# A change to a kernel

A Trainium2 kernel in raw Bass for eight cores. Each change is traced through the code before it is run; then its result is given, and at the end why.

## The inputs

The reference program's inputs, by name, type and shape, before any split over the cores:

~~~text
x: float32 [1, 16, 2048, 2048]
L0_conv_w: float32 [1, 16, 16]
L0_conv_qw1: float32 [1, 2048, 1, 2, 16]
L0_conv_qw2: float32 [1, 2048, 1, 2, 16]
L0_conv_kw1: float32 [1, 2048, 1, 2, 16]
L0_conv_kw2: float32 [1, 2048, 1, 2, 16]
L0_conv_qdd: float32 [1, 2048, 1, 16]
L0_conv_kdd: float32 [1, 2048, 1, 16]
L1_conv_qw1: float32 [1, 2048, 1, 2, 16]
L1_conv_qw2: float32 [1, 2048, 1, 2, 16]
L1_conv_kw1: float32 [1, 2048, 1, 2, 16]
L1_conv_kw2: float32 [1, 2048, 1, 2, 16]
L1_conv_qdd: float32 [1, 2048, 1, 16]
L1_conv_kdd: float32 [1, 2048, 1, 16]
L1_conv_w: float32 [1, 16, 16]
~~~

## The kernel

This version passes the check below.

~~~python
from contextlib import ExitStack
import concourse.bass as bass
from concourse import mybir
ALU = mybir.AluOpType
ACT = mybir.ActivationFunctionType
AX = mybir.AxisListType
F32 = mybir.dt.float32
P = 128
LAYERS = 2
RANK = 2
CORES = 8
TB = 128
SB = 2
MATS = TB
BATCHES = TB // MATS
PIECES = 1
SIDE = 128
PAIRS = SIDE // SB
GROUP = 8
GROUPS = SIDE // GROUP
GROUP_PAIRS = GROUP // SB
SLOTS = 4
ROUND = GROUP * SLOTS
ROUNDS = SIDE // ROUND
RINGS = 2
STAGES = 8
AHEAD = STAGES - RINGS
FIRSTS = RANK + 1
DEPTH = 3
WARMUPS = 9
PARTS = 2
PHASES = (("k", 0), ("q", 0), ("q", 1), ("k", 1))
def build(nc, x, base, q_factors, k_factors, out):
    STRIPS, HALVES = x.shape[:2]
    M = base.shape[2]
    FACTORS = FIRSTS + RANK * M
    E = P // M
    BLOCKS = STRIPS // PAIRS
    TILES = [(h, bl) for h in range(HALVES) for bl in range(BLOCKS)]
    STEPS = [(tile, p, r) for tile in range(len(TILES)) for p in range(len(PHASES)) for r in range(ROUNDS)]
    assert x.shape[2] == 1 and TB == SIDE
    def table_of(step):
        tile, p, r = STEPS[step]
        kind, layer = PHASES[p]
        return kind, layer, TILES[tile][kind == "k"], r
    first_step = {}
    for step in range(len(STEPS)):
        first_step.setdefault(table_of(step), step)
    fresh = [step for step in range(len(STEPS)) if first_step[table_of(step)] == step]
    again = [step for step in range(len(STEPS)) if step not in fresh]
    whole, early, late = range(ROUND), range(ROUND // 2), range(ROUND // 2, ROUND)
    dve_steps = (1, 3)
    items = {"dve": [(0, early)] + [(step, whole) for step in dve_steps]}
    items["pool"] = [(0, late)] + [(step, whole) for step in fresh if step and step not in dve_steps]
    with ExitStack() as ctx:
        def sb(name, shape):
            return ctx.enter_context(nc.sbuf_tensor(name, shape, F32))
        def sem(name):
            return ctx.enter_context(nc.semaphore(name))
        tiles_sb = [sb(f"tile{h}", [P, PAIRS, SIDE, SB]) for h in range(2)]
        ring = sb("ring", [P, RINGS, ROUND, M, E])
        table = sb("table", [P, STAGES, ROUND, M])
        ident = sb("ident", [P, P])
        same_e = sb("same_e", [P, E])
        same_m = sb("same_m", [P, M])
        base_sb = sb("base_sb", [P, LAYERS, M])
        warm = sb("warm", [P, 1])
        factors = {b: sb(f"{b}_factors", [P, DEPTH, ROUND, FACTORS]) for b in items}
        diags = {b: sb(f"{b}_diag", [P, ROUND, M]) for b in items}
        tables = nc.dram_tensor("tables", [len(fresh), P, ROUND, M], F32).ap()
        prod = ctx.enter_context(nc.psum_tensor("prod", [P, SLOTS, GROUP, P], F32))
        base_loaded = sem("base_loaded")
        x_loaded = [sem(f"x_loaded{c}") for c in range(GROUPS)]
        stored = [sem(f"stored{c}") for c in range(GROUPS)]
        factors_loaded = {b: [sem(f"{b}_factors_loaded{i}") for i in range(DEPTH)] for b in items}
        ident_zero = sem("ident_zero")
        ident_ready = sem("ident_ready")
        masks_ready = sem("masks_ready")
        base_ready = sem("base_ready")
        warmed = sem("warmed")
        multiplied_out = {b: sem(f"{b}_multiplied_out") for b in items}
        summed = {b: sem(f"{b}_summed") for b in items}
        built = {b: sem(f"{b}_built") for b in items}
        saved = [sem(f"saved{i}") for i in range(STAGES)]
        reloaded = [sem(f"reloaded{i}") for i in range(STAGES)]
        filled = {b: [sem(f"{b}_filled{i}") for i in range(RINGS)] for b in ("dve", "act")}
        first_filled = {b: sem(f"{b}_first_filled") for b in filled}
        multiplied = sem("multiplied")
        act_evac = sem("act_evac")
        dve_evac = sem("dve_evac")
        part_multiplied = sem("part_multiplied")
        part_added = sem("part_added")
        def group(tile, p, b):
            return (tile * len(PHASES) + p) * GROUPS + b
        def evacuated(tile, p, b):
            return (act_evac, dve_evac)[p % 2], (tile * 2 + p // 2) * GROUPS + b + 1
        own_es = {"dve": range(E // 2), "act": range(E // 2, E)}
        def wait_filled(eng, step):
            for b in ("dve", "act"):
                eng.wait_ge(filled[b][step % RINGS], step // RINGS + 1)
        def built_by(step, those):
            b = "dve" if (step, those) in items["dve"] else "pool"
            return built[b], items[b].index((step, those)) + 1
        def slot_count(some, step):
            return sum(s % STAGES == step % STAGES and s <= step for s in some)
        def saved_by(step):
            return saved[step % STAGES], slot_count(fresh, step) * 16
        def make(eng, b, i):
            step, those = items[b][i]
            kind, layer = table_of(step)[:2]
            count = len(those)
            sums = sum(2 if table_of(o)[0] == "q" else 1 for o, _ in items[b][:i])
            entries, diag = table[:, step % STAGES, those.start:those.stop, :], diags[b][:, :count, :]
            factor = factors[b][:, i % DEPTH, :count, :]
            first = factor[:, :, :RANK].rearrange("p r (f o) -> p r f o", o=1).broadcast_to([P, count, RANK, M])
            of_diag = factor[:, :, RANK:FIRSTS].broadcast_to([P, count, M])
            second = factor[:, :, FIRSTS:].rearrange("p r (f n) -> p r f n", f=RANK)
            eng.wait_ge(factors_loaded[b][i % DEPTH], (i // DEPTH + 1) * 16)
            if i:
                eng.wait_ge(built[b], i)
            eng.tensor_tensor(diag, same_m[:, :].rearrange("p (o n) -> p o n", o=1).broadcast_to([P, count, M]),
                              of_diag, ALU.mult).then_inc(multiplied_out[b], 1)
            eng.tensor_tensor(second, second, first, ALU.mult).then_inc(multiplied_out[b], 1)
            if kind == "q":
                eng.wait_ge(base_ready, 1)
                eng.wait_ge(multiplied_out[b], i * 2 + 1)
                eng.tensor_tensor(diag, diag, base_sb[:, layer, :].rearrange("p (o n) -> p o n", o=1).broadcast_to(
                    [P, count, M]), ALU.add).then_inc(summed[b], 1)
                sums += 1
            if step >= STAGES:
                wait_filled(eng, step - STAGES)
                if step - STAGES in fresh:
                    eng.wait_ge(*saved_by(step - STAGES))
            eng.wait_ge(multiplied_out[b], i * 2 + 2)
            eng.tensor_tensor(entries, second[:, :, 0, :], second[:, :, 1, :], ALU.add).then_inc(summed[b], 1)
            eng.wait_ge(summed[b], sums + 1)
            eng.tensor_tensor(entries, entries, diag, ALU.add).then_inc(built[b], 1)
        def ready_to_spread(eng, step, those):
            if step >= RINGS:
                tile, p, r = STEPS[step - RINGS]
                eng.wait_ge(multiplied, group(tile, p, r * SLOTS + SLOTS - 1) + 1)
            if step in fresh:
                eng.wait_ge(*built_by(step, those))
            else:
                eng.wait_ge(reloaded[step % STAGES], slot_count(again, step) * 16)
        def to_spread(step, those, e):
            return (ring[:, step % RINGS, those.start:those.stop, :, e],
                    table[:, step % STAGES, those.start:those.stop, :])
        def tile_of(tile, p, b):
            kind, layer = PHASES[p]
            buf = tiles_sb[(tile + 1 - layer) % 2]
            if kind == "k":
                return buf[:, b * GROUP_PAIRS:(b + 1) * GROUP_PAIRS, :, :]
            return buf[:, :, b * GROUP:(b + 1) * GROUP, :]
        def products(p, b):
            v = prod[:, b % SLOTS, :, :]
            if PHASES[p][0] == "k":
                return v.rearrange("p (a w) t -> p a t w", w=SB)
            return v.rearrange("p t (a w) -> p a t w", w=SB)
        part_pairs = GROUP_PAIRS // PARTS
        def in_parts(tile, p, b):
            return group(tile, p, b) >= group(len(TILES), 0, 0) - SLOTS
        def parts_of(b):
            first = (b - (GROUPS - SLOTS)) * PARTS + 1
            return [(first + i, slice(i * part_pairs, (i + 1) * part_pairs)) for i in range(PARTS)]
        block = ctx.enter_context(nc.Block())
        @block.sync
        def _(sp):
            def strips(of, tile, those):
                h, bl = TILES[tile]
                first = bl * PAIRS
                return of[first + those.start:first + those.stop, h, 0, :, :, :].rearrange("a p t w -> p a t w")
            def load_x(tile, c):
                those = slice(c * GROUP_PAIRS, (c + 1) * GROUP_PAIRS)
                sp.dma_start(tiles_sb[tile % 2][:, those, :, :], strips(x, tile, those)).then_inc(x_loaded[c], 16)
            def store(tile, c):
                first = c * GROUP_PAIRS
                if not in_parts(tile, 3, c):
                    sp.wait_ge(*evacuated(tile, 3, c))
                    sp.dma_start(strips(out, tile, slice(first, first + GROUP_PAIRS)), tile_of(tile, 3, c)
                                 ).then_inc(stored[c], 16)
                    return
                for n, part in parts_of(c):
                    sp.wait_ge(part_added, n)
                    sp.dma_start(strips(out, tile, slice(first + part.start, first + part.stop)),
                                 tile_of(tile, 3, c)[:, part, :, :]).then_inc(stored[c], 16)
            def load_factors(b, i):
                step, those = items[b][i]
                kind, layer, which, r = table_of(step)
                if i >= DEPTH:
                    sp.wait_ge(built[b], i - DEPTH + 1)
                dst = factors[b][:, i % DEPTH, :len(those), :].rearrange("p r f -> p (r f)")
                first = r * ROUND + those.start
                if kind == "q":
                    src = q_factors[layer, which, 0][:, first * FACTORS:(first + len(those)) * FACTORS]
                else:
                    first = (which * SIDE + first) // SB
                    src = k_factors[layer, first:first + len(those) // SB, 0, :, :].rearrange("a p f -> p a f")
                    dst = dst.rearrange("p (a f) -> p a f", f=SB * FACTORS)
                sp.dma_start(dst, src).then_inc(factors_loaded[b][i % DEPTH], 16)
            def save(step):
                for those in (early, late) if step == 0 else (whole,):
                    sp.wait_ge(*built_by(step, those))
                sp.dma_start(tables[fresh.index(step)], table[:, step % STAGES, :, :]
                             ).then_inc(saved[step % STAGES], 16)
            def reload(step):
                wait_filled(sp, step - STAGES)
                if step - STAGES in fresh:
                    sp.wait_ge(*saved_by(step - STAGES))
                origin = first_step[table_of(step)]
                sp.wait_ge(*saved_by(origin))
                sp.dma_start(table[:, step % STAGES, :, :], tables[fresh.index(origin)]
                             ).then_inc(reloaded[step % STAGES], 16)
            load_factors("dve", 0)
            load_factors("pool", 0)
            load_x(0, 0)
            load_factors("dve", 1)
            load_x(0, 1)
            load_factors("pool", 1)
            load_x(0, 2)
            sp.dma_start(base_sb[:, :, :], base.rearrange("l p n -> p l n")).then_inc(base_loaded, 16)
            load_x(0, 3)
            load_factors("dve", 2)
            load_x(0, 4)
            load_factors("pool", 2)
            for c in range(5, 9):
                load_x(0, c)
            load_factors("pool", 3)
            for c in range(9, GROUPS):
                load_x(0, c)
            for step, (tile, p, r) in enumerate(STEPS):
                if step in fresh:
                    save(step)
                later = step + AHEAD
                if later in again:
                    reload(later)
                elif (later, whole) in items["pool"] and items["pool"].index((later, whole)) > DEPTH:
                    load_factors("pool", items["pool"].index((later, whole)))
                if p == 3:
                    for c in range(r * SLOTS, (r + 1) * SLOTS):
                        if tile + 1 < len(TILES):
                            sp.wait_ge(multiplied, group(tile, p, c) + 1)
                            load_x(tile + 1, c)
                        store(tile, c)
            for c in range(GROUPS):
                sp.wait_ge(stored[c], (len(TILES) + (PARTS - 1) * in_parts(len(TILES) - 1, 3, c)) * 16)
        @block.gpsimd
        def _(pool):
            pool.memset(ident[:, :], 0.0).then_inc(ident_zero, 1)
            pool.wait_ge(ident_zero, 1)
            pool.affine_select(out=ident[:, :], in_=ident[:, :], compare_op=ALU.not_equal, fill=1.0,
                               base=0, pattern=[[-1, P]], channel_multiplier=1).then_inc(ident_ready, 1)
            pool.wait_ge(masks_ready, 2)
            for i in range(len(items["pool"])):
                make(pool, "pool", i)
        @block.vector
        def _(dve):
            def spread(step, those, es):
                ready_to_spread(dve, step, those)
                for e in es:
                    dst, src = to_spread(step, those, e)
                    last = dve.tensor_scalar(dst, src, same_e[:, e:e + 1], None, ALU.mult)
                last.then_inc(first_filled["dve"] if those == early else filled["dve"][step % RINGS], 1)
            def evacuate(tile, p, b):
                there = tile_of(tile, p, b)
                if in_parts(tile, p, b):
                    for n, part in parts_of(b):
                        dve.wait_ge(part_multiplied, n)
                        dve.tensor_tensor(there[:, part, :, :], products(p, b)[:, part, :, :], there[:, part, :, :],
                                          ALU.add).then_inc(part_added, 1)
                    return
                dve.wait_ge(multiplied, group(tile, p, b) + 1)
                dve.tensor_tensor(there, products(p, b), there, ALU.add).then_inc(dve_evac, 1)
            dve.wait_ge(ident_ready, 1)
            dve.tensor_reduce(same_m[:, :], ident[:, :].rearrange("p (m e) -> p m e", e=E), AX.X, ALU.add
                              ).then_inc(masks_ready, 1)
            dve.tensor_reduce(same_e[:, :], ident[:, :].rearrange("p (m e) -> p e m", e=E), AX.X, ALU.add
                              ).then_inc(masks_ready, 1)
            dve.wait_ge(masks_ready, 2)
            make(dve, "dve", 0)
            spread(0, early, own_es["dve"])
            spread(0, late, own_es["dve"])
            for step, (tile, p, r) in enumerate(STEPS):
                if step + 1 in dve_steps:
                    make(dve, "dve", dve_steps.index(step + 1) + 1)
                if step + 1 < len(STEPS):
                    spread(step + 1, whole, own_es["dve"])
                if step == 0:
                    dve.wait_ge(base_loaded, 16)
                    dve.tensor_tensor(base_sb[:, :, :], base_sb[:, :, :],
                                      same_m[:, :].rearrange("p (o n) -> p o n", o=1).broadcast_to([P, LAYERS, M]),
                                      ALU.add).then_inc(base_ready, 1)
                if p % 2:
                    if r == 0:
                        dve.wait_ge(*evacuated(tile, p - 1, GROUPS - 1))
                    for s in range(SLOTS):
                        evacuate(tile, p, r * SLOTS + s)
        @block.scalar
        def _(act):
            def spread(step, those, es):
                ready_to_spread(act, step, those)
                for e in es:
                    dst, src = to_spread(step, those, e)
                    last = act.activation(dst, src, ACT.Copy, scale=same_e[:, e:e + 1])
                last.then_inc(first_filled["act"] if those == early else filled["act"][step % RINGS], 1)
            def evacuate(tile, p, b):
                if p == 0 and tile:
                    act.wait_ge(stored[b], tile * 16)
                act.wait_ge(multiplied, group(tile, p, b) + 1)
                act.activation(tile_of(tile, p, b), products(p, b), ACT.Copy).then_inc(act_evac, 1)
            act.wait_ge(masks_ready, 2)
            act.activation(warm[:, :], same_e[:, :1], ACT.Copy).then_inc(warmed, 1)
            act.wait_ge(warmed, 1)
            spread(0, early, own_es["act"])
            spread(0, late, own_es["act"])
            for step, (tile, p, r) in enumerate(STEPS):
                if step + 1 < len(STEPS):
                    spread(step + 1, whole, own_es["act"])
                if p % 2 == 0:
                    for s in range(SLOTS):
                        evacuate(tile, p, r * SLOTS + s)
        @block.tensor
        def _(pe):
            pe.wait_ge(ident_ready, 1)
            for j in range(WARMUPS):
                pe.matmul(prod[:, SLOTS - 1, j % GROUP, :], ident[:, :], ident[:, :], start=True, stop=True)
            for step, (tile, p, r) in enumerate(STEPS):
                kind, layer = PHASES[p]
                src = tiles_sb[(tile + layer) % 2]
                for s in range(SLOTS):
                    b = r * SLOTS + s
                    g = group(tile, p, b)
                    if step == 0 and s == 0:
                        pe.wait_ge(first_filled["dve"], 1)
                        pe.wait_ge(first_filled["act"], 1)
                    elif s == 0 or (step == 0 and s * GROUP == late.start):
                        wait_filled(pe, step)
                    if g >= SLOTS:
                        pe.wait_ge(*evacuated(*divmod((g - SLOTS) // GROUPS, len(PHASES)), (g - SLOTS) % GROUPS))
                    if p == 0:
                        pe.wait_ge(x_loaded[b], tile * 16 + 16)
                    if p == 2:
                        pe.wait_ge(*evacuated(tile, 1, b))
                    for j in range(GROUP):
                        at = b * GROUP + j
                        cols = src[:, at // SB, :, at % SB] if kind == "k" else src[:, :, at, :]
                        last = pe.matmul(prod[:, s, j, :], ring[:, step % RINGS, s * GROUP + j, :, :].rearrange(
                            "p n e -> p (n e)"), cols, start=True, stop=True)
                        if in_parts(tile, p, b) and (j + 1) % (part_pairs * SB) == 0:
                            last.then_inc(part_multiplied, 1)
                    if not in_parts(tile, p, b):
                        last.then_inc(multiplied, 1)
def kernel(**inputs):
    import numpy as np
    import concourse.bacc as bacc
    from concourse.bass_utils import run_bass_kernel_spmd
    _, M, T, S = inputs["x"].shape
    E = P // M
    HALVES = T // E // TB
    STRIPS = S // CORES // SB
    arrays = [{} for _ in range(CORES)]
    nc = bacc.Bacc("TRN2", target_bir_lowering=False, num_devices=1)
    def dram(name, every):
        for core, a in enumerate(every):
            arrays[core][name] = a
        return nc.dram_tensor(name, every[0].shape, F32, kind="ExternalInput").ap()
    def layers(part):
        return np.stack([np.asarray(inputs[f"L{l}_conv_{part}"]) for l in range(LAYERS)]).squeeze()
    def own(a):
        return [np.ascontiguousarray(c) for c in a]
    xs = np.asarray(inputs["x"]).reshape(M, E, HALVES, BATCHES, MATS, CORES, STRIPS, SB)
    x = dram("x_tiles", own(xs.transpose(5, 6, 2, 3, 0, 1, 4, 7).reshape(CORES, STRIPS, HALVES, BATCHES, P, MATS, SB)))
    base = dram("base", [np.repeat(layers("w"), E, axis=1)] * CORES)
    def factors(kind):
        first = np.concatenate([layers(kind + "w1"), layers(kind + "dd")[:, :, None]], axis=2)
        second = layers(kind + "w2")
        first = first.transpose(3, 0, 1, 2)
        second = np.broadcast_to(second.reshape(1, *second.shape[:2], RANK * M), (*first.shape[:3], RANK * M))
        return np.concatenate([first, second], axis=3)
    q = factors("q").reshape(M, LAYERS, E, HALVES, PIECES, -1).transpose(1, 3, 4, 0, 2, 5)
    q_factors = dram("q_factors", [np.ascontiguousarray(q).reshape(LAYERS, HALVES, PIECES, P, -1)] * CORES)
    k = factors("k").reshape(M, LAYERS, CORES, STRIPS, PIECES, -1).transpose(2, 1, 3, 4, 0, 5)
    k_factors = dram("k_factors", own(np.repeat(k, E, axis=4)))
    out = nc.dram_tensor("out_tiles", x.shape, F32, kind="ExternalOutput").ap()
    build(nc, x, base, q_factors, k_factors, out)
    r = run_bass_kernel_spmd(nc, arrays, core_ids=list(range(CORES)))
    ys = np.stack([r.results[c]["out_tiles"] for c in range(CORES)])
    ys = ys.reshape(CORES, STRIPS, HALVES, BATCHES, M, E, MATS, SB).transpose(4, 5, 2, 3, 6, 0, 1, 7)
    return np.ascontiguousarray(ys).reshape(1, M, T, S)
~~~

## The check

Each version is built for the chip and then run in the instruction-level simulator with its race detector on. The run must end, and the outputs must be finite and agree with the reference within bounds. A version can fail by a data race, a semaphore race, a deadlock, NaN or inf, wrong values, a read of memory that it has not written, or a refusal by the build. The simulator fills memory that was never written with NaN and refuses most reads of bytes that still belong to an earlier tile.

## Change 1, to the kernel above

~~~diff
--- before.py
+++ after.py
@@ -19,14 +19,15 @@
 GROUP = 8
 GROUPS = SIDE // GROUP
 GROUP_PAIRS = GROUP // SB
-SLOTS = 4
-ROUND = GROUP * SLOTS
-ROUNDS = SIDE // ROUND
+STEP = 32
+STEP_GROUPS = STEP // GROUP
+STEP_PAIRS = STEP // SB
+ROUNDS = SIDE // STEP
+SLOTS = 3
 RINGS = 2
-STAGES = 8
-AHEAD = STAGES - RINGS
+K_SLOTS = 4
 FIRSTS = RANK + 1
-DEPTH = 3
+DEPTHS = {"dve": 2, "pool": 3}
 WARMUPS = 9
 PARTS = 2
 PHASES = (("k", 0), ("q", 0), ("q", 1), ("k", 1))
@@ -36,43 +37,54 @@
     FACTORS = FIRSTS + RANK * M
     E = P // M
     BLOCKS = STRIPS // PAIRS
+    PIECE = SIDE // E
+    PIECE_PAIRS = PIECE // SB
     TILES = [(h, bl) for h in range(HALVES) for bl in range(BLOCKS)]
     STEPS = [(tile, p, r) for tile in range(len(TILES)) for p in range(len(PHASES)) for r in range(ROUNDS)]
-    assert x.shape[2] == 1 and TB == SIDE
-    def table_of(step):
-        tile, p, r = STEPS[step]
-        kind, layer = PHASES[p]
-        return kind, layer, TILES[tile][kind == "k"], r
-    first_step = {}
-    for step in range(len(STEPS)):
-        first_step.setdefault(table_of(step), step)
-    fresh = [step for step in range(len(STEPS)) if first_step[table_of(step)] == step]
-    again = [step for step in range(len(STEPS)) if step not in fresh]
-    whole, early, late = range(ROUND), range(ROUND // 2), range(ROUND // 2, ROUND)
-    dve_steps = (1, 3)
-    items = {"dve": [(0, early)] + [(step, whole) for step in dve_steps]}
-    items["pool"] = [(0, late)] + [(step, whole) for step in fresh if step and step not in dve_steps]
+    K_STEPS = [step for step, (_, p, _) in enumerate(STEPS) if PHASES[p][0] == "k"]
+    assert x.shape[2] == 1 and TB == SIDE and STEP % PIECE == 0
+    early, late = range(STEP // 2), range(STEP // 2, STEP)
+    items = {
+        "dve": [("first", early)] + [("piece", (layer, bl)) for layer, bl in ((0, 0), (1, 0), (0, 1), (1, 1))],
+        "pool": [("first", late)] + [("rows", (h, layer, r)) for h in range(HALVES) for layer in range(LAYERS)
+                                     for r in range(ROUNDS)],
+    }
+    def chunks_of(step):
+        if step == 0:
+            return [("dve", range(0, 1)), ("act", range(1, 2)), ("dve", range(2, 3)), ("act", range(3, 4))]
+        tile, p, _ = STEPS[step - 1]
+        if p % 2 == 0:
+            return [("dve", range(0, 2)), ("dve", range(2, 4))]
+        if tile < BLOCKS:
+            return [("act", range(0, 3)), ("dve", range(3, 4))]
+        return [("act", range(0, 2)), ("pool", range(2, 3)), ("dve", range(3, 4))]
     with ExitStack() as ctx:
         def sb(name, shape):
             return ctx.enter_context(nc.sbuf_tensor(name, shape, F32))
         def sem(name):
             return ctx.enter_context(nc.semaphore(name))
         tiles_sb = [sb(f"tile{h}", [P, PAIRS, SIDE, SB]) for h in range(2)]
-        ring = sb("ring", [P, RINGS, ROUND, M, E])
-        table = sb("table", [P, STAGES, ROUND, M])
+        ring = sb("ring", [P, RINGS, STEP, M, E])
+        q_table = sb("q_table", [P, LAYERS, ROUNDS, STEP, M])
+        k_table = sb("k_table", [P, K_SLOTS, STEP, M])
+        pieces = sb("pieces", [P, 2, PIECE, M])
         ident = sb("ident", [P, P])
         same_e = sb("same_e", [P, E])
         same_m = sb("same_m", [P, M])
+        same_m_of_piece = sb("same_m_of_piece", [P, M])
         base_sb = sb("base_sb", [P, LAYERS, M])
         warm = sb("warm", [P, 1])
-        factors = {b: sb(f"{b}_factors", [P, DEPTH, ROUND, FACTORS]) for b in items}
-        diags = {b: sb(f"{b}_diag", [P, ROUND, M]) for b in items}
-        tables = nc.dram_tensor("tables", [len(fresh), P, ROUND, M], F32).ap()
+        largest = {"dve": PIECE, "pool": STEP}
+        factors = {b: sb(f"{b}_factors", [P, DEPTHS[b], largest[b], FACTORS]) for b in items}
+        diags = {b: sb(f"{b}_diag", [P, largest[b], M]) for b in items}
+        columns = nc.dram_tensor("columns", [LAYERS, BLOCKS, E, M, PIECE * M], F32).ap()
         prod = ctx.enter_context(nc.psum_tensor("prod", [P, SLOTS, GROUP, P], F32))
+        mask = ctx.enter_context(nc.psum_tensor("mask", [P, E], F32))
+        idle = ctx.enter_context(nc.psum_tensor("idle", [P, P], F32))
         base_loaded = sem("base_loaded")
         x_loaded = [sem(f"x_loaded{c}") for c in range(GROUPS)]
         stored = [sem(f"stored{c}") for c in range(GROUPS)]
-        factors_loaded = {b: [sem(f"{b}_factors_loaded{i}") for i in range(DEPTH)] for b in items}
+        factors_loaded = {b: [sem(f"{b}_factors_loaded{i}") for i in range(DEPTHS[b])] for b in items}
         ident_zero = sem("ident_zero")
         ident_ready = sem("ident_ready")
         masks_ready = sem("masks_ready")
@@ -81,10 +93,9 @@
         multiplied_out = {b: sem(f"{b}_multiplied_out") for b in items}
         summed = {b: sem(f"{b}_summed") for b in items}
         built = {b: sem(f"{b}_built") for b in items}
-        saved = [sem(f"saved{i}") for i in range(STAGES)]
-        reloaded = [sem(f"reloaded{i}") for i in range(STAGES)]
-        filled = {b: [sem(f"{b}_filled{i}") for i in range(RINGS)] for b in ("dve", "act")}
-        first_filled = {b: sem(f"{b}_first_filled") for b in filled}
+        saved = [sem(f"saved{i}") for i in range(LAYERS * BLOCKS)]
+        k_loaded = [sem(f"k_loaded{i}") for i in range(K_SLOTS)]
+        filled = {b: [sem(f"{b}_filled{i}") for i in range(RINGS)] for b in ("dve", "act", "pool")}
         multiplied = sem("multiplied")
         act_evac = sem("act_evac")
         dve_evac = sem("dve_evac")
@@ -94,66 +105,93 @@
             return (tile * len(PHASES) + p) * GROUPS + b
         def evacuated(tile, p, b):
             return (act_evac, dve_evac)[p % 2], (tile * 2 + p // 2) * GROUPS + b + 1
-        own_es = {"dve": range(E // 2), "act": range(E // 2, E)}
-        def wait_filled(eng, step):
-            for b in ("dve", "act"):
-                eng.wait_ge(filled[b][step % RINGS], step // RINGS + 1)
-        def built_by(step, those):
-            b = "dve" if (step, those) in items["dve"] else "pool"
-            return built[b], items[b].index((step, those)) + 1
-        def slot_count(some, step):
-            return sum(s % STAGES == step % STAGES and s <= step for s in some)
-        def saved_by(step):
-            return saved[step % STAGES], slot_count(fresh, step) * 16
+        def filled_by(step, slot):
+            b = next(b for b, slots in chunks_of(step) if slot in slots)
+            before = sum(o == b for s in range(step % RINGS, step, RINGS) for o, _ in chunks_of(s))
+            those = [slots for o, slots in chunks_of(step) if o == b]
+            return filled[b][step % RINGS], before + next(i for i, slots in enumerate(those) if slot in slots) + 1
+        def wait_spread(eng, step):
+            for _, slots in chunks_of(step):
+                eng.wait_ge(*filled_by(step, slots[0]))
+        def built_by(b, kind, what):
+            return built[b], items[b].index((kind, what)) + 1
+        def k_slot(step):
+            return K_STEPS.index(step) % K_SLOTS
+        def k_loads(step):
+            return K_STEPS.index(step) // K_SLOTS + (k_slot(step) > 0)
+        def table_of(step):
+            tile, p, r = STEPS[step]
+            kind, layer = PHASES[p]
+            return k_table[:, k_slot(step), :, :] if kind == "k" else q_table[:, layer, r, :, :]
+        def factor_dmas(b, i):
+            return E if items[b][i][0] == "piece" else 1
+        def factors_there(b, i):
+            depth = DEPTHS[b]
+            return factors_loaded[b][i % depth], sum(factor_dmas(b, o) for o in range(i % depth, i + 1, depth)) * 16
         def make(eng, b, i):
-            step, those = items[b][i]
-            kind, layer = table_of(step)[:2]
-            count = len(those)
-            sums = sum(2 if table_of(o)[0] == "q" else 1 for o, _ in items[b][:i])
-            entries, diag = table[:, step % STAGES, those.start:those.stop, :], diags[b][:, :count, :]
-            factor = factors[b][:, i % DEPTH, :count, :]
+            kind, what = items[b][i]
+            count = {"first": STEP // 2, "piece": PIECE, "rows": STEP}[kind]
+            sums = sum(2 if o == "rows" else 1 for o, _ in items[b][:i])
+            diag, factor = diags[b][:, :count, :], factors[b][:, i % DEPTHS[b], :count, :]
             first = factor[:, :, :RANK].rearrange("p r (f o) -> p r f o", o=1).broadcast_to([P, count, RANK, M])
             of_diag = factor[:, :, RANK:FIRSTS].broadcast_to([P, count, M])
             second = factor[:, :, FIRSTS:].rearrange("p r (f n) -> p r f n", f=RANK)
-            eng.wait_ge(factors_loaded[b][i % DEPTH], (i // DEPTH + 1) * 16)
+            same = same_m_of_piece if kind == "piece" else same_m
+            if kind == "first":
+                entries = k_table[:, 0, what.start:what.stop, :]
+            elif kind == "piece":
+                entries = pieces[:, i % 2, :, :]
+            else:
+                h, layer, r = what
+                entries = q_table[:, layer, r, :, :]
+            eng.wait_ge(*factors_there(b, i))
             if i:
                 eng.wait_ge(built[b], i)
-            eng.tensor_tensor(diag, same_m[:, :].rearrange("p (o n) -> p o n", o=1).broadcast_to([P, count, M]),
+            eng.tensor_tensor(diag, same[:, :].rearrange("p (o n) -> p o n", o=1).broadcast_to([P, count, M]),
                               of_diag, ALU.mult).then_inc(multiplied_out[b], 1)
             eng.tensor_tensor(second, second, first, ALU.mult).then_inc(multiplied_out[b], 1)
-            if kind == "q":
+            if kind == "piece" and i > 2:
+                eng.wait_ge(saved[i - 3], 16)
+            if kind == "rows":
                 eng.wait_ge(base_ready, 1)
                 eng.wait_ge(multiplied_out[b], i * 2 + 1)
                 eng.tensor_tensor(diag, diag, base_sb[:, layer, :].rearrange("p (o n) -> p o n", o=1).broadcast_to(
                     [P, count, M]), ALU.add).then_inc(summed[b], 1)
                 sums += 1
-            if step >= STAGES:
-                wait_filled(eng, step - STAGES)
-                if step - STAGES in fresh:
-                    eng.wait_ge(*saved_by(step - STAGES))
+                if h:
+                    wait_spread(eng, STEPS.index((h * BLOCKS - 1, PHASES.index(("q", layer)), r)))
             eng.wait_ge(multiplied_out[b], i * 2 + 2)
             eng.tensor_tensor(entries, second[:, :, 0, :], second[:, :, 1, :], ALU.add).then_inc(summed[b], 1)
             eng.wait_ge(summed[b], sums + 1)
             eng.tensor_tensor(entries, entries, diag, ALU.add).then_inc(built[b], 1)
-        def ready_to_spread(eng, step, those):
+        def ready_to_spread(eng, step, slots):
+            tile, p, r = STEPS[step]
             if step >= RINGS:
-                tile, p, r = STEPS[step - RINGS]
-                eng.wait_ge(multiplied, group(tile, p, r * SLOTS + SLOTS - 1) + 1)
-            if step in fresh:
-                eng.wait_ge(*built_by(step, those))
+                before = STEPS[step - RINGS]
+                eng.wait_ge(multiplied, group(*before[:2], before[2] * STEP_GROUPS + slots[-1]) + 1)
+            if step == 0:
+                eng.wait_ge(built["dve" if slots[-1] * GROUP < late.start else "pool"], 1)
+            elif PHASES[p][0] == "k":
+                eng.wait_ge(k_loaded[k_slot(step)], k_loads(step) * 32)
             else:
-                eng.wait_ge(reloaded[step % STAGES], slot_count(again, step) * 16)
-        def to_spread(step, those, e):
-            return (ring[:, step % RINGS, those.start:those.stop, :, e],
-                    table[:, step % STAGES, those.start:those.stop, :])
+                eng.wait_ge(*built_by("pool", "rows", (TILES[tile][0], PHASES[p][1], r)))
+        def matrices(slots):
+            return slice(slots.start * GROUP, slots.stop * GROUP)
+        def spread_e(step, slots, e):
+            return ring[:, step % RINGS, matrices(slots), :, e], table_of(step)[:, matrices(slots), :]
+        def spread_all(step, slots, of_e):
+            shape = [P, len(slots) * GROUP, M, E]
+            return (ring[:, step % RINGS, matrices(slots), :, :],
+                    table_of(step)[:, matrices(slots), :].rearrange("p j (n o) -> p j n o", o=1).broadcast_to(shape),
+                    of_e[:, :].rearrange("p (a b e) -> p a b e", a=1, b=1).broadcast_to(shape), ALU.mult)
         def tile_of(tile, p, b):
             kind, layer = PHASES[p]
             buf = tiles_sb[(tile + 1 - layer) % 2]
             if kind == "k":
                 return buf[:, b * GROUP_PAIRS:(b + 1) * GROUP_PAIRS, :, :]
             return buf[:, :, b * GROUP:(b + 1) * GROUP, :]
-        def products(p, b):
-            v = prod[:, b % SLOTS, :, :]
+        def products(tile, p, b):
+            v = prod[:, group(tile, p, b) % SLOTS, :, :]
             if PHASES[p][0] == "k":
                 return v.rearrange("p (a w) t -> p a t w", w=SB)
             return v.rearrange("p t (a w) -> p a t w", w=SB)
@@ -164,6 +202,27 @@
             first = (b - (GROUPS - SLOTS)) * PARTS + 1
             return [(first + i, slice(i * part_pairs, (i + 1) * part_pairs)) for i in range(PARTS)]
         block = ctx.enter_context(nc.Block())
+        def load_factors(eng, b, i):
+            kind, what = items[b][i]
+            if i >= DEPTHS[b]:
+                eng.wait_ge(built[b], i - DEPTHS[b] + 1)
+            there, loaded = factors[b][:, i % DEPTHS[b], :, :], factors_loaded[b][i % DEPTHS[b]]
+            if kind == "rows":
+                h, layer, r = what
+                eng.dma_start(there.rearrange("p r f -> p (r f)"),
+                              q_factors[layer, h, 0][:, r * STEP * FACTORS:(r + 1) * STEP * FACTORS]
+                              ).then_inc(loaded, 16)
+            elif kind == "first":
+                eng.dma_start(there[:, :len(what), :].rearrange("p (a w) f -> p a (w f)", w=SB),
+                              k_factors[0, what.start // SB:what.stop // SB, 0, :, :].rearrange("a p f -> p a f")
+                              ).then_inc(loaded, 16)
+            else:
+                layer, bl = what
+                for share in range(E):
+                    first = bl * PAIRS + share * PIECE_PAIRS
+                    some = k_factors[layer, first:first + PIECE_PAIRS, 0, :, :].rearrange("a (m e) f -> e m a f", e=E)
+                    eng.dma_start(there[share * M:(share + 1) * M, :, :].rearrange("p (a w) f -> p a (w f)", w=SB),
+                                  some[0]).then_inc(loaded, 16)
         @block.sync
         def _(sp):
             def strips(of, tile, those):
@@ -184,60 +243,60 @@
                     sp.wait_ge(part_added, n)
                     sp.dma_start(strips(out, tile, slice(first + part.start, first + part.stop)),
                                  tile_of(tile, 3, c)[:, part, :, :]).then_inc(stored[c], 16)
-            def load_factors(b, i):
-                step, those = items[b][i]
-                kind, layer, which, r = table_of(step)
-                if i >= DEPTH:
-                    sp.wait_ge(built[b], i - DEPTH + 1)
-                dst = factors[b][:, i % DEPTH, :len(those), :].rearrange("p r f -> p (r f)")
-                first = r * ROUND + those.start
-                if kind == "q":
-                    src = q_factors[layer, which, 0][:, first * FACTORS:(first + len(those)) * FACTORS]
-                else:
-                    first = (which * SIDE + first) // SB
-                    src = k_factors[layer, first:first + len(those) // SB, 0, :, :].rearrange("a p f -> p a f")
-                    dst = dst.rearrange("p (a f) -> p a f", f=SB * FACTORS)
-                sp.dma_start(dst, src).then_inc(factors_loaded[b][i % DEPTH], 16)
-            def save(step):
-                for those in (early, late) if step == 0 else (whole,):
-                    sp.wait_ge(*built_by(step, those))
-                sp.dma_start(tables[fresh.index(step)], table[:, step % STAGES, :, :]
-                             ).then_inc(saved[step % STAGES], 16)
-            def reload(step):
-                wait_filled(sp, step - STAGES)
-                if step - STAGES in fresh:
-                    sp.wait_ge(*saved_by(step - STAGES))
-                origin = first_step[table_of(step)]
-                sp.wait_ge(*saved_by(origin))
-                sp.dma_start(table[:, step % STAGES, :, :], tables[fresh.index(origin)]
-                             ).then_inc(reloaded[step % STAGES], 16)
-            load_factors("dve", 0)
-            load_factors("pool", 0)
+            def save(n):
+                layer, bl = items["dve"][n + 1][1]
+                sp.wait_ge(built["dve"], n + 2)
+                sp.dma_start(columns[layer, bl].rearrange("e m f -> (e m) f"),
+                             pieces[:, (n + 1) % 2, :, :].rearrange("p r n -> p (r n)")).then_inc(saved[n], 16)
+            def load_columns(i):
+                step = K_STEPS[i]
+                tile, p, r = STEPS[step]
+                what = PHASES[p][1], TILES[tile][1]
+                if i >= K_SLOTS:
+                    wait_spread(sp, K_STEPS[i - K_SLOTS])
+                sp.wait_ge(saved[items["dve"].index(("piece", what)) - 1], 16)
+                for half in range(STEP // PIECE):
+                    some = columns[what[0], what[1], r * (STEP // PIECE) + half]
+                    sp.dma_start(k_table[:, i % K_SLOTS, half * PIECE:(half + 1) * PIECE, :].rearrange("p r n -> p (r n)"),
+                                 some.rearrange("m (o f) -> m o f", o=1).broadcast_to([M, E, PIECE * M])
+                                 ).then_inc(k_loaded[i % K_SLOTS], 16)
+            load_factors(sp, "dve", 0)
+            load_factors(sp, "pool", 0)
             load_x(0, 0)
-            load_factors("dve", 1)
             load_x(0, 1)
-            load_factors("pool", 1)
-            load_x(0, 2)
+            load_factors(sp, "pool", 1)
             sp.dma_start(base_sb[:, :, :], base.rearrange("l p n -> p l n")).then_inc(base_loaded, 16)
-            load_x(0, 3)
-            load_factors("dve", 2)
-            load_x(0, 4)
-            load_factors("pool", 2)
-            for c in range(5, 9):
+            for c in range(2, 5):
                 load_x(0, c)
-            load_factors("pool", 3)
-            for c in range(9, GROUPS):
+            save(0)
+            for i in range(1, K_SLOTS):
+                load_columns(i)
+            load_x(0, 5)
+            load_x(0, 6)
+            load_factors(sp, "pool", 2)
+            for c in range(7, 12):
                 load_x(0, c)
+            load_factors(sp, "pool", 3)
+            for c in range(12, GROUPS):
+                load_x(0, c)
+            load_factors(sp, "dve", 2)
+            for i in range(4, 1 + LAYERS * ROUNDS):
+                load_factors(sp, "pool", i)
+            save(1)
+            for i in range(K_SLOTS, 2 * K_SLOTS):
+                load_columns(i)
+            for n in range(2, LAYERS * BLOCKS):
+                load_factors(sp, "dve", n + 1)
+                save(n)
             for step, (tile, p, r) in enumerate(STEPS):
-                if step in fresh:
-                    save(step)
-                later = step + AHEAD
-                if later in again:
-                    reload(later)
-                elif (later, whole) in items["pool"] and items["pool"].index((later, whole)) > DEPTH:
-                    load_factors("pool", items["pool"].index((later, whole)))
+                if step in K_STEPS:
+                    i = K_STEPS.index(step) + K_SLOTS
+                    if 2 * K_SLOTS <= i < len(K_STEPS):
+                        load_columns(i)
+                if p in (1, 2) and tile % BLOCKS == BLOCKS - 1 and tile + 1 < len(TILES):
+                    load_factors(sp, "pool", 1 + TILES[tile + 1][0] * LAYERS * ROUNDS + (p - 1) * ROUNDS + r)
                 if p == 3:
-                    for c in range(r * SLOTS, (r + 1) * SLOTS):
+                    for c in range(r * STEP_GROUPS, (r + 1) * STEP_GROUPS):
                         if tile + 1 < len(TILES):
                             sp.wait_ge(multiplied, group(tile, p, c) + 1)
                             load_x(tile + 1, c)
@@ -250,91 +309,100 @@
             pool.wait_ge(ident_zero, 1)
             pool.affine_select(out=ident[:, :], in_=ident[:, :], compare_op=ALU.not_equal, fill=1.0,
                                base=0, pattern=[[-1, P]], channel_multiplier=1).then_inc(ident_ready, 1)
-            pool.wait_ge(masks_ready, 2)
+            pool.wait_ge(masks_ready, 4)
             for i in range(len(items["pool"])):
                 make(pool, "pool", i)
+            for step in range(1, len(STEPS)):
+                for b, slots in chunks_of(step):
+                    if b == "pool":
+                        ready_to_spread(pool, step, slots)
+                        pool.tensor_tensor(*spread_all(step, slots, same_e)).then_inc(filled["pool"][step % RINGS], 1)
         @block.vector
         def _(dve):
-            def spread(step, those, es):
-                ready_to_spread(dve, step, those)
-                for e in es:
-                    dst, src = to_spread(step, those, e)
-                    last = dve.tensor_scalar(dst, src, same_e[:, e:e + 1], None, ALU.mult)
-                last.then_inc(first_filled["dve"] if those == early else filled["dve"][step % RINGS], 1)
+            def spread(step, at=None):
+                for i, (b, slots) in enumerate(chunks_of(step)):
+                    if b == "dve" and at in (None, i):
+                        ready_to_spread(dve, step, slots)
+                        dve.tensor_tensor(*spread_all(step, slots, mask)).then_inc(filled["dve"][step % RINGS], 1)
             def evacuate(tile, p, b):
                 there = tile_of(tile, p, b)
                 if in_parts(tile, p, b):
                     for n, part in parts_of(b):
                         dve.wait_ge(part_multiplied, n)
-                        dve.tensor_tensor(there[:, part, :, :], products(p, b)[:, part, :, :], there[:, part, :, :],
-                                          ALU.add).then_inc(part_added, 1)
+                        dve.tensor_tensor(there[:, part, :, :], products(tile, p, b)[:, part, :, :],
+                                          there[:, part, :, :], ALU.add).then_inc(part_added, 1)
                     return
                 dve.wait_ge(multiplied, group(tile, p, b) + 1)
-                dve.tensor_tensor(there, products(p, b), there, ALU.add).then_inc(dve_evac, 1)
+                dve.tensor_tensor(there, products(tile, p, b), there, ALU.add).then_inc(dve_evac, 1)
             dve.wait_ge(ident_ready, 1)
             dve.tensor_reduce(same_m[:, :], ident[:, :].rearrange("p (m e) -> p m e", e=E), AX.X, ALU.add
                               ).then_inc(masks_ready, 1)
             dve.tensor_reduce(same_e[:, :], ident[:, :].rearrange("p (m e) -> p e m", e=E), AX.X, ALU.add
                               ).then_inc(masks_ready, 1)
-            dve.wait_ge(masks_ready, 2)
+            dve.tensor_reduce(mask[:, :], ident[:, :].rearrange("p (m e) -> p e m", e=E), AX.X, ALU.add
+                              ).then_inc(masks_ready, 1)
+            dve.tensor_reduce(same_m_of_piece[:, :], ident[:, :].rearrange("p (e m) -> p m e", e=E), AX.X, ALU.add
+                              ).then_inc(masks_ready, 1)
+            dve.wait_ge(masks_ready, 4)
             make(dve, "dve", 0)
-            spread(0, early, own_es["dve"])
-            spread(0, late, own_es["dve"])
+            spread(0, at=0)
+            make(dve, "dve", 1)
+            spread(0, at=2)
+            dve.wait_ge(base_loaded, 16)
+            dve.tensor_tensor(base_sb[:, :, :], base_sb[:, :, :],
+                              same_m[:, :].rearrange("p (o n) -> p o n", o=1).broadcast_to([P, LAYERS, M]),
+                              ALU.add).then_inc(base_ready, 1)
             for step, (tile, p, r) in enumerate(STEPS):
-                if step + 1 in dve_steps:
-                    make(dve, "dve", dve_steps.index(step + 1) + 1)
-                if step + 1 < len(STEPS):
-                    spread(step + 1, whole, own_es["dve"])
-                if step == 0:
-                    dve.wait_ge(base_loaded, 16)
-                    dve.tensor_tensor(base_sb[:, :, :], base_sb[:, :, :],
-                                      same_m[:, :].rearrange("p (o n) -> p o n", o=1).broadcast_to([P, LAYERS, M]),
-                                      ALU.add).then_inc(base_ready, 1)
-                if p % 2:
-                    if r == 0:
-                        dve.wait_ge(*evacuated(tile, p - 1, GROUPS - 1))
-                    for s in range(SLOTS):
-                        evacuate(tile, p, r * SLOTS + s)
+                if p % 2 == 0:
+                    spread(step + 1)
+                    if (tile, p) == (0, 2) and r < LAYERS * BLOCKS - 1:
+                        make(dve, "dve", r + 2)
+                    continue
+                if r == 0:
+                    dve.wait_ge(*evacuated(tile, p - 1, GROUPS - 1))
+                for s in range(STEP_GROUPS):
+                    evacuate(tile, p, r * STEP_GROUPS + s)
+                    if s == 1 and step + 1 < len(STEPS):
+                        spread(step + 1)
         @block.scalar
         def _(act):
-            def spread(step, those, es):
-                ready_to_spread(act, step, those)
-                for e in es:
-                    dst, src = to_spread(step, those, e)
-                    last = act.activation(dst, src, ACT.Copy, scale=same_e[:, e:e + 1])
-                last.then_inc(first_filled["act"] if those == early else filled["act"][step % RINGS], 1)
+            def spread(step, at=None):
+                for i, (b, slots) in enumerate(chunks_of(step)):
+                    if b == "act" and at in (None, i):
+                        ready_to_spread(act, step, slots)
+                        for e in range(E):
+                            dst, src = spread_e(step, slots, e)
+                            last = act.activation(dst, src, ACT.Copy, scale=same_e[:, e:e + 1])
+                        last.then_inc(filled["act"][step % RINGS], 1)
             def evacuate(tile, p, b):
                 if p == 0 and tile:
                     act.wait_ge(stored[b], tile * 16)
                 act.wait_ge(multiplied, group(tile, p, b) + 1)
-                act.activation(tile_of(tile, p, b), products(p, b), ACT.Copy).then_inc(act_evac, 1)
-            act.wait_ge(masks_ready, 2)
+                act.activation(tile_of(tile, p, b), products(tile, p, b), ACT.Copy).then_inc(act_evac, 1)
+            load_factors(act, "dve", 1)
+            act.wait_ge(masks_ready, 4)
             act.activation(warm[:, :], same_e[:, :1], ACT.Copy).then_inc(warmed, 1)
             act.wait_ge(warmed, 1)
-            spread(0, early, own_es["act"])
-            spread(0, late, own_es["act"])
+            spread(0)
             for step, (tile, p, r) in enumerate(STEPS):
-                if step + 1 < len(STEPS):
-                    spread(step + 1, whole, own_es["act"])
                 if p % 2 == 0:
-                    for s in range(SLOTS):
-                        evacuate(tile, p, r * SLOTS + s)
+                    for s in range(STEP_GROUPS):
+                        evacuate(tile, p, r * STEP_GROUPS + s)
+                elif step + 1 < len(STEPS):
+                    spread(step + 1)
         @block.tensor
         def _(pe):
             pe.wait_ge(ident_ready, 1)
             for j in range(WARMUPS):
-                pe.matmul(prod[:, SLOTS - 1, j % GROUP, :], ident[:, :], ident[:, :], start=True, stop=True)
+                pe.matmul(idle[:, :], ident[:, :], ident[:, :], start=True, stop=True)
             for step, (tile, p, r) in enumerate(STEPS):
                 kind, layer = PHASES[p]
                 src = tiles_sb[(tile + layer) % 2]
-                for s in range(SLOTS):
-                    b = r * SLOTS + s
+                for s in range(STEP_GROUPS):
+                    b = r * STEP_GROUPS + s
                     g = group(tile, p, b)
-                    if step == 0 and s == 0:
-                        pe.wait_ge(first_filled["dve"], 1)
-                        pe.wait_ge(first_filled["act"], 1)
-                    elif s == 0 or (step == 0 and s * GROUP == late.start):
-                        wait_filled(pe, step)
+                    if s in [slots[0] for _, slots in chunks_of(step)]:
+                        pe.wait_ge(*filled_by(step, s))
                     if g >= SLOTS:
                         pe.wait_ge(*evacuated(*divmod((g - SLOTS) // GROUPS, len(PHASES)), (g - SLOTS) % GROUPS))
                     if p == 0:
@@ -344,7 +412,7 @@
                     for j in range(GROUP):
                         at = b * GROUP + j
                         cols = src[:, at // SB, :, at % SB] if kind == "k" else src[:, :, at, :]
-                        last = pe.matmul(prod[:, s, j, :], ring[:, step % RINGS, s * GROUP + j, :, :].rearrange(
+                        last = pe.matmul(prod[:, g % SLOTS, j, :], ring[:, step % RINGS, s * GROUP + j, :, :].rearrange(
                             "p n e -> p (n e)"), cols, start=True, stop=True)
                         if in_parts(tile, p, b) and (j + 1) % (part_pairs * SB) == 0:
                             last.then_inc(part_multiplied, 1)
~~~

### Trace

1. The diff in order.
- Constants: `SLOTS` 4 to 3, `STEP` 32, `K_SLOTS` 4, `DEPTHS` 2 and 3.
- `items` and `chunks_of` replace fresh/again steps and halves of E.
- SBUF: `q_table`, `k_table`, `pieces`, `same_m_of_piece`. DRAM: `columns`. PSUM: `mask`, `idle`.
- Semaphores: `saved` (4), `k_loaded` (4), `filled` with pool.
- Helpers `filled_by`, `wait_spread`, `k_loads`, `factors_there`, `make`, `ready_to_spread`, `spread_all`, `products`.
- Sync: `save`, `load_columns`, a new issue order. Pool also spreads; DVE interleaves; ACT issues one factor load; PE uses `g % SLOTS` and `idle`.

2. Shapes. `k_loads(step) * 32` needs two DMAs per load, so `STEP // PIECE` is 2: PIECE 16, E 8, M 16, FACTORS 35. The four piece items give BLOCKS 2. With HALVES 2 there are 4 tiles, 64 steps and 32 K_STEPS.

3. SBUF bytes per partition: tiles 131072, ring 32768, q_table 16384, k_table 8192, pieces 2048, ident 512, same_e 32, two same_m 128, base 128, warm 4, DVE factors 4480, pool factors 13440, diags 1024 + 2048. The sum is 212260. The usable 208 KiB is about 212,800, so about 550 bytes remain, and padding `warm` to 32 bytes costs 28. It fits.

4. PSUM: `prod` is 3 * 4096 = 12288 bytes, six banks. `mask` takes 32 bytes, `idle` 512. Could both lie in bank 6? PE writes `idle` and DVE writes `mask`, both merely after `ident_ready`, so a shared bank would be an unordered pair; the Trainium skill's PSUM page counts collisions by bank and quadrant, not by address. One bank per tensor gives exactly 8 banks and no meeting. The raw allocator's rounding is not in the printed lines, so this stays a risk. After the warmups PE touches only `prod`.

5. Operands. `spread_all(step, slots, mask)` takes one SBUF input and one PSUM input, within the one-PSUM-input limit. The pool form uses `same_e` in SBUF, so GpSimd never touches PSUM. Output and inputs are [128, J, 16, 8], J 8 to 16. `mask` is written in fp32.

6. Piece contents. `some[0]` is [16, 8, 70], partition m*8 of `k_factors`, where every e is a copy. It goes to partitions share*16+m. `same_m_of_piece` reduces `(e m)` over e, giving 1 at p % 16, which matches. `columns[layer, bl]` flattened `(e m)` keeps that order. `load_columns` reads piece r*2+half as [16, 8, 256] by broadcast into [128, 256]: partition m*8+e gets row m. The two shapes differ in rank but hold 32768 elements each; whether the builder accepts that is not printed.

7. DVE factor counts. Item 1 (slot 1) waits for 8*16 = 128, issued by ACT; item 2 (slot 0) for 16 + 128 = 144; item 3 for 256; item 4 for 272. Each reload waits `built["dve"] >= i - 1`, after the older wait was met. Item 3 rewrites pieces slot 1 behind `saved[0]`, item 4 slot 0 behind `saved[1]`. `summed` waits are i+1 on DVE and 1+2i on pool for i ≥ 1, as incremented.

8. `k_loaded`: K index 0 is built in place by DVE and pool. Index 1 waits 32, index 4 (slot 0) 32, index 5 64, index 31 (slot 3) 256. A reload follows `wait_spread` of the former user, covering every chunk; each chunk waited for the earlier load. No two loads of one slot overlap.

9. Does the sync queue block in a cycle? `save(0)` needs DVE item 1, made before the loop from ACT's load. `save(1)` needs item 2, made at step 8. Reaching step 8 needs all x loads, columns 1 to 3 and pool rows 1 to 8, all issued earlier. Rows item 8 waits `built["pool"] >= 6`; pool needs only factors and `base_ready`, which DVE gives before its loop. Items 3 and 4 are made at steps 9 and 10; their loads precede `save(2)` and `save(3)`. Columns 4 to 7 serve steps 12 to 15. No cycle.

10. Middle: step 12's iteration loads K index 8 for step 16 after step 12's spread, and needs `saved[2]`, already issued. Step 15's iteration loads index 11 for step 19; its stores need only evacuations. At step 15 DVE spreads step 16 after two evacuations, waiting on a load issued at step 12's iteration. This closes too.

11. q_table reuse: item 9 waits the spread of tile 1, phase 1, r 0; item 16 that of phase 2, r 3. Sync loads items 9 to 16 in tile 1 phases 1 and 2, behind builds i-3. Pool spreads start at step 37, after all builds, and `built_by` gates tile 2.

12. Ring and filled. `ready_to_spread` waits for the last group of its chunk two steps back; PE completes matmuls in program order, per the Trainium skill's TensorE page. So DVE-to-ACT changes of writer are ordered by PE. `filled_by` counts chunks of the same parity: step 2, slot 0 waits DVE 3 after two at step 0. PE waits at each chunk's first slot.

13. PSUM slots: group 3 reuses slot 0 behind the evacuation of group 0; group 16 waits for group 13 on `act_evac`; group 255 waits for 252 on `dve_evac`, which is b 12, not in parts. In parts are b 13 to 15, with part numbers 1 to 6; `stored[13]` ends at 80, `stored[12]` at 64. No wait on `multiplied` needs the last three groups.

14. Weighing: the protocol closes everywhere traced. The riskiest new access is the `mask` write beside `idle` matmuls, closed only if PSUM tensors take whole banks; the rank mismatch in `load_columns` follows. The `saved`/`wait_spread` pair closes the reloads. The forecast is a pass.

Verdict before the run: it passes the check (chance of passing: 77 in 100).

### Result

The version passed the check.

## Why change 1 passed

A near version deadlocked:

~~~text
DeadlockException: Deadlock detected!
simulate(): machine quiescent with 18 timeline(s) still parked — deadlock:
  core 0 I-100: parked on SemWait { wait: SyncWait { sync_type: semaphore, id: 147, ant_name: Some("dve_built"), wait_mode: sem_ge_imm, wait_value: Some(3), wait_reg: None }, receive_overhead_ns: 0 }
  core 0 I-1509: parked on SemWait { wait: SyncWait { sync_type: semaphore, id: 163, ant_name: Some("multiplied"), wait_mode: sem_ge_imm, wait_value: Some(37), wait_reg: None }, receive_overhead_ns: 8 }
[cut]
~~~

From that version to this one:

~~~diff
--- before.py
+++ after.py
@@ -280,15 +280,13 @@
             for c in range(12, GROUPS):
                 load_x(0, c)
-            for n in range(1, LAYERS * BLOCKS):
+            load_factors(sp, "dve", 2)
+            for i in range(4, 1 + LAYERS * ROUNDS):
+                load_factors(sp, "pool", i)
+            save(1)
+            for i in range(K_SLOTS, 2 * K_SLOTS):
+                load_columns(i)
+            for n in range(2, LAYERS * BLOCKS):
                 load_factors(sp, "dve", n + 1)
-                if n == 1:
-                    load_factors(sp, "pool", 4)
-                    load_factors(sp, "pool", 5)
                 save(n)
-                if n == 1:
-                    for i in range(K_SLOTS, 2 * K_SLOTS):
-                        load_columns(i)
-                    for i in range(6, ROUNDS * LAYERS + 1):
-                        load_factors(sp, "pool", i)
             for step, (tile, p, r) in enumerate(STEPS):
                 if step in K_STEPS:
~~~

The fragile place is the sync queue's issue order around `save(1)`. `save(1)` waits for `built["dve"]` at 3, so DVE item 2 must be finished. In the DVE loop that item is made at step 8 by `make(dve, "dve", r + 2)`, directly after `spread(step + 1)`. Spreading step 9 (layer 1, r 1) waits for pool rows item 6, `pool_built` at 7.

Here `for i in range(4, 1 + LAYERS * ROUNDS)` issues pool items 4 to 8 before `save(1)`, so item 6's factors arrive. The load of item 8 waits only for `built["pool"]` at 6, which Pool reaches without help from anything later on sync.

Of these five, the near version issued only items 4 and 5 before that wait and items 6 to 8 after it. Sync waited for DVE item 2, DVE for pool item 6, and Pool for a load behind sync's wait.

The message fits. `dve_built` at 3 is `save(1)`. `multiplied` at 37 is likely ACT waiting to evacuate group 36, the first group of step 9, whose ring was never filled. The DVE and Pool waits lie in the cut part. The deciding rule comes from the code: sync issues in program order, and a wait blocks every load behind it.

On a chip. No chip run of this version is shown, and a pass in the simulator leaves that open.

The trace in hindsight. The forecast was right. Step 9 decided it: it asked whether the sync queue can block in a cycle and found the loads issued before `save(1)`. It did not name the link through `spread(9)`.

One count there is false: reaching the make at step 8 needs "pool rows 1 to 8". The true need is rows 1 to 6, because step 9 uses item 6; item 6 is the first of the three loads the near version left behind the wait.

The other sums recount correctly, including 212260 bytes, the `k_loaded` waits and part numbers 1 to 6. Steps 4 and 6 left bank rounding and the rank mismatch to unprinted behaviour. The pass shows that the builder accepted the DMA and that no bank conflict was reported.

To carry over. When loads and saves are reordered on one in-order DMA queue, take each blocking wait, follow its producer back through everything that producer's engine must do first, and check that every load this needs is issued before the wait.
